# A change to a kernel

A Trainium2 kernel in raw Bass. Each change is traced through the code before it is run; then its result is given, and at the end why.

## The inputs

From the reference program:

~~~python
kernel_name = 'mk_metaformer_d1_conv_nchw256_r2_aac45d'
~~~

The reference program's inputs, by name, type and shape:

~~~text
x: float32 [2, 128, 128, 128]
L0_conv_Wq: float32 [128, 128]
L0_conv_bq: float32 [128]
L0_conv_Wkv: float32 [256, 128]
L0_conv_bkv: float32 [256]
L0_conv_Wproj: float32 [128, 128]
L0_conv_bproj: float32 [128]
L0_conv_bias_table: float32 [225, 8]
L0_ffn_W_gat: float32 [128, 16]
L0_ffn_att_src: float32 [4, 4]
L0_ffn_att_dst: float32 [4, 4]
L0_ffn_b_gat: float32 [16]
L0_ffn_ln_gamma: float32 [16]
L0_ffn_ln_beta: float32 [16]
L0_ffn_W1: float32 [4, 128, 256]
L0_ffn_b1: float32 [4, 256]
L0_ffn_W2: float32 [4, 256, 128]
L0_ffn_b2: float32 [4, 128]
L0_ffn_edge_index: int32 [2, 524288]
~~~

## The kernel

This version passes the check below. Parts that the changes do not touch are left out, as marked.

~~~python
from contextlib import ExitStack
import numpy as np
import concourse.bass as bass
from concourse import mybir
F32 = mybir.dt.float32
BF16 = mybir.dt.bfloat16
I32 = mybir.dt.int32
U32 = mybir.dt.uint32
ALU = mybir.AluOpType
ACT = mybir.ActivationFunctionType
AX = mybir.AxisListType.X
P = 128
C = 128
IMGS, H, W = 2, 128, 128
M = IMGS * H * W
NH, DK, WS, SS = 8, 16, 8, 4
# ... lines 17 to 20 left out
HTOK = STOK // 2
REL = (2 * WS - 1) ** 2
EDGES = 524288
EC = EDGES // P
TC = M // P
MERGED = EDGES + M
GH, NE = 4, 4
GC = GH * NE
ROW = GC + 2 * GH
FF = 256
SRC_BITS = 15
KEY_BASE = 256
U = 64
BIG = 1.0e30
# ... lines 35 to 74 left out
def relative_one_hot():
    co = np.stack(np.meshgrid(np.arange(WS), np.arange(WS), indexing="ij")).reshape(2, -1)
    rel = co[:, :, None] - co[:, None, :] + (WS - 1)
    idx = rel[0] * (2 * WS - 1) + rel[1]
# ... lines 79 to 87 left out
UNROLL = 3
# ... lines 89 to 92 left out
SLOTS = 4
# ... lines 94 to 96 left out
def share(count, slot, first, last):
    def weight(i):
        early = 4 if i == 0 else 1.3 if SLOTS <= i < 2 * SLOTS else 1
        return SLOT_WEIGHT[i % SLOTS] * early
    total = sum(weight(i) for i in range(first, last + 1))
    before = sum(weight(i) for i in range(first, slot))
# ... lines 103 to 112 left out
OPEN = 4
class Done:
    def __init__(self, eng, semaphore, start=0):
        self.eng, self.sem, self.n = eng, semaphore, start
    def step(self, ins):
        ins.then_inc(self.sem, 1)
        self.n += 1
    def settle(self):
        self.eng.wait_ge(self.sem, self.n)
def program(nc, x, wq_t, bq, wkv_t, bkv, wproj_t, bproj, bias_table, w_gat, att_src, att_dst, b_gat, ln_gamma,
            ln_beta, w1, b1, w2, b2, edges, const, rel_hot, out):
    node_rows = nc.dram_tensor("node_rows", (M, ROW), F32, kind="Internal").ap()
    edge_rows = nc.dram_tensor("edge_rows", (MERGED, ROW), F32, kind="Internal").ap()
    x1_dram = nc.dram_tensor("x1_dram", (C, M), F32, kind="Internal").ap()
    xn_dram = nc.dram_tensor("xn_dram", (C, M), F32, kind="Internal").ap()
    line = nc.dram_tensor("line", (MERGED + EDGES,), I32, kind="Internal").ap()
    y_dram = nc.dram_tensor("y_dram", (M // 512, C, NE * 512), F32, kind="Internal").ap()
    gate_dram = nc.dram_tensor("gate_dram", (2, P, P), F32, kind="Internal").ap()
    with ExitStack() as ctx:
        scopes = [ctx]
        def sb(name, shape, dt=F32):
            return scopes[-1].enter_context(nc.sbuf_tensor(name, shape, dt))
        def sem(name):
            return ctx.enter_context(nc.semaphore(name))
        bank = ctx.enter_context(nc.psum_tensor("bank", [P, 8, 512], F32))
        cst = sb("cst", [P, CONST_COLS])
        def con(name):
            return cst[:, CONST[name][0]:CONST[name][1]]
        keys = [sb("key_a", [P, EC + TC]), sb("key_b", [P, EC + TC])]
        dst_f = sb("dst_f", [P, EC + TC + 2])
# ... lines 143 to 156 left out
        turned = sem("turned")
        turned_copy = sem("turned_copy")
        sorted_ = sem("sorted")
        evac = [sem(f"evac{b}") for b in range(2)]
        full = [sem(f"full{b}") for b in range(2)]
        x_loaded = [sem(f"x_loaded{b}") for b in range(UNROLL)]
        rstd_ready = sem("rstd_ready")
        xn_done = sem("xn_done")
        s_full = sem("s_full")
        biased = sem("biased")
        centered = sem("centered")
        exp_ready = sem("exp_ready")
        probs_ready = sem("probs_ready")
        pt_full = [sem(f"pt_full{b}") for b in range(2)]
        pt_evac = [sem(f"pt_evac{b}") for b in range(2)]
        strip_stored = [sem(f"strip_stored{b}") for b in range(UNROLL)]
        strip_saved = sem("strip_saved")
# ... lines 174 to 177 left out
        chunk_step = sem("chunk_step")
# ... lines 179 to 181 left out
        edges_met = sem("edges_met")
# ... lines 183 to 188 left out
        places_stored = sem("places_stored")
        packed_loaded = sem("packed_loaded")
# ... lines 191 to 211 stand in the diff
        chain_turned = sem("chain_turned")
        chain_diff = sem("chain_diff")
# ... lines 214 to 220 left out
        gate_step = sem("gate_step")
# ... lines 222 to 225 left out
        gates_ready = sem("gates_ready")
# ... lines 227 to 231 left out
        spread = sem("spread")
        weighed = sem("weighed")
        fin_ready = sem("fin_ready")
        fin_saved = sem("fin_saved")
# ... lines 236 to 242 stand in the diff
        wq_s = sb("wq_s", [C, C])
        wkv_s = sb("wkv_s", [C, 2 * C])
        wproj_s = sb("wproj_s", [C, C])
        loops_i = sb("loops_i", [P, 2, 32, 8], I32)
# ... lines 247 to 274 left out
        node = [sb(f"node{b}", [P, WS, ROW]) for b in range(UNROLL)]
        scopes.pop()
        stage_b.close()
# ... lines 278 to 291 stand in the diff
        adst_in = sb("adst_in", [P, GH, U + 1])
        adst = sb("adst", [P, GH, U + 1])
# ... lines 294 to 301 stand in the diff
        ends = sb("ends", [P, 2, ROW])
        w1_s = sb("w1_s", [C, NE, FF])
        w2_s = sb("w2_s", [P, NE, 2, C])
        b1_s = sb("b1_s", [P, NE, 2])
        b2_s = sb("b2_s", [C, NE])
        xm = [sb(f"xm{b}", [C, 512]) for b in range(2)]
        hid = scratch_i[:, EC + TC:EC + TC + NE * 2 * 512].bitcast(F32).rearrange("p (k t) -> p k t", t=512)
        yt = [scratch_i[:, 2048 * b:2048 * b + 2048].bitcast(F32).rearrange("p (e t) -> p e t", e=NE)
# ... lines 310 to 355 left out
        def dve_setup(d):
# ... lines 357 to 373 left out
            e.sem_inc(setup_done, 1)
        def make_keys(d):
# ... lines 376 to 378 left out
            base = keys[0][:, 0:EC].bitcast(I32)
# ... lines 380 to 389 left out
            e.sem_inc(keys_made, 1)
# ... lines 391 to 421 left out
        def sort_slot(d, t, q):
            e = d.eng
            at = slot_of(t, q)
# ... lines 425 to 507 left out
        def round_dve(e, t, d, own):
            _, has_n, has_c = has(t)
            par = (t - 2) % UNROLL
            def scores(g):
# ... lines 512 to 518 left out
                sums = bank[:, 0:4, :].rearrange("p (a b) (w x) -> p a (b w) x", a=2, w=4)
# ... lines 520 to 617 left out
        def round_pe(e, t, k, strips, loads, turns=0, across=None, back=None):
            has_m, has_n, has_c = strips
            now, before, last = k, (k - 1) % UNROLL, (k - 2) % UNROLL
# ... lines 621 to 769 left out
        def round_act(e, t, strips, turns=0, across=False, back=False):
            has_m, has_n, has_c = strips
            def copy_transposed(g):
                if not has_c:
                    return
                for wp in range(4):
                    b = wp % 2
                    e.wait_ge(pt_full[b], t * 4 + 2 * g + wp // 2 + 1 + OPEN)
                    e.activation(pt[:, 2 * wp:2 * wp + 2], bank[:, 4 + b, :].rearrange(
                        "p (w h t) -> p w h t", w=2, h=2), ACT.Copy).then_inc(pt_evac[b], 1)
            def copy_attention(g, u):
# ... lines 781 to 783 left out
                e.activation(ot[:, 8 * g:8 * g + 8], bank[:, 6 + u % 2, :].rearrange(
                    "p (w i j) -> p w i j", i=WS, j=WS), ACT.Copy).then_inc(evac[u % 2], 1)
            def centered_copy(n, u0):
                for j in range(2):
# ... lines 788 to 790 left out
                    e.activation(xc[n][:, j], bank[:, 6 + u % 2, :], ACT.Copy).then_inc(evac[u % 2], 1)
            def log_variance(n, u0):
                for j in range(2):
                    u = u0 + j
                    wait_full(e, t, u)
                    e.activation(rstd[n][:, j], bank[:, 6 + u % 2, :], ACT.Ln,
                                 bias=eps[:, n:n + 1]).then_inc(evac[u % 2], 1)
            def inverse_std(n, u0):
                for j in range(2):
                    wait_evac(e, t, u0 + j)
                    e.activation(rstd[n][:, j], rstd[n][:, j], ACT.Exp, scale=-0.5).then_inc(rstd_ready, 1)
            def exponentials(g):
# ... lines 803 to 805 left out
                e.wait_ge(centered, t * 2 + g + 1 + OPEN)
                e.activation(prob[g][:, :, :, :], prob[g][:, :, :, :], ACT.Exp).then_inc(exp_ready, 1)
# ... lines 808 to 824 left out
            if has_n:
                for g in range(2):
# ... lines 827 to 836 left out
                    a.then_inc(evac[g], 1)
# ... lines 838 to 842 left out
            if has_m:
                e.wait_ge(s_full, t * 2 + 2 + OPEN)
                for g in range(2):
# ... lines 846 to 849 left out
                    e.activation(q2[:, wins, 1, :], src, ACT.Identity, bias=vec[:, 5:6],
                                 scale=con("odd")).then_inc(evac[0], 1)
# ... lines 852 to 854 left out
                    e.activation(k2[:, wins, 1, :], src, ACT.Identity, bias=vec[:, 8:9],
                                 scale=con("pair_odd")).then_inc(evac[1], 1)
# ... lines 857 to 859 left out
        def round_pool(e, t, k, strips):
            has_m, has_n, has_c = strips
            now, last = k, (k - 2) % UNROLL
            for j in range(2):
# ... lines 864 to 866 left out
                e.wait_ge(rstd_ready, t * 4 + j + 1 + OPEN)
                if not isinstance(t, int) or t > 0:
                    e.wait_ge(full[1], t * USES - (USES - 6) + OPEN)
# ... lines 870 to 876 left out
                e.tensor_tensor(o[:, :, NWIN - 1, SS:WS], a[:, :, 0:SS], s[:, :, 0:SS],
                                ALU.mult).then_inc(xn_done, 1)
            for j in range(2):
                if not has_c:
                    pass_over(e, xn_done, t * 4 + 2 + j, 1)
                    continue
                e.wait_ge(rstd_ready, t * 4 + 3 + j + OPEN)
                e.wait_ge(strip_saved, t - 3 + OPEN)
# ... lines 885 to 912 stand in the diff
            def own(ins):
                place_n[0] += 1
                ins.then_inc(place_step, 1)
            def settle():
                e.wait_ge(place_step, place_n[0])
            if c == 0:
                e.wait_ge(edges_met, 16 * 3)
                for a, w, o in ((0, EC, 0), (EC + 1, TC, EC)):
                    own(e.tensor_tensor(places[:, o:o + w].bitcast(F32), dst_f[:, a + 1:a + 1 + w],
                                        dst_f[:, a:a + w], ALU.not_equal))
                return
            if c == 1:
                e.wait_ge(ramp_loaded, 16)
                for a, w, o in ((1, EC, 0), (EC + 2, TC, EC)):
                    own(e.tensor_tensor(moved[:, o:o + w].bitcast(F32), moved[:, o:o + w].bitcast(F32),
                                        dst_f[:, a:a + w], ALU.subtract))
                settle()
                own(e.tensor_tensor(places, places.bitcast(F32), moved[:, :].bitcast(F32), ALU.mult))
                return
            if c % 2 == 0 and c <= PLACE_LAST:
                k = c // 2 - 1
                if k:
                    e.wait_ge(moved_loaded, 16 * 2 * k)
                    own(e.tensor_tensor(places, places, moved[:, :], ALU.add))
                settle()
                if k == PLACE_STEPS:
                    e.sem_inc(places_done, 1)
                    return
                own(e.tensor_scalar(moved[:, :], places, k, 1, ALU.logical_shift_right, ALU.bitwise_and))
                settle()
                own(e.tensor_tensor(moved[:, :], moved[:, :], places, ALU.mult))
                settle()
                e.tensor_tensor(places, places, moved[:, :], ALU.subtract).then_inc(moved_made, 1)
                return
            if c == PLACE_LAST + 2:
                e.wait_ge(packed_loaded, 16)
                e.tensor_copy(packed_f[:, :, :], packed_i[:, :, :]).then_inc(packed_ready, 1)
# ... lines 950 to 956 stand in the diff
                e.dma_start(line[0:EDGES].rearrange("(p f) -> p f", p=P), moved[:, 0:EC]).then_inc(moved_stored, 16)
                e.dma_start(line[EDGES:MERGED].rearrange("(p f) -> p f", p=P), moved[:, EC:]
                            ).then_inc(moved_stored, 16)
            elif c % 2 and 3 <= c < PLACE_LAST:
# ... lines 961 to 971 left out
            elif c == PLACE_LAST + 1:
                e.wait_ge(places_stored, 16)
                e.dma_start(packed_i[:, :, :], line[1:1 + M].rearrange("(a h l) -> h a l", h=P, l=P)
                            ).then_inc(packed_loaded, 16)
# ... lines 976 to 1083 stand in the diff
            return dst_f[:, 1:2] if n == 0 else dst_f[:, EC + 2:EC + 3]
        def dve_run_rows(d):
            e = d.eng
            for n, (a, w) in enumerate(((1, EC), (EC + 2, TC))):
                d.step(e.tensor_scalar(run_flag[:, 0:w], dst_f[:, a:a + w], first_dst(n), None, ALU.is_equal))
                d.settle()
                d.step(e.tensor_reduce(run_len[:, n:n + 1], run_flag[:, 0:w], AX, ALU.add))
                d.settle()
            d.step(e.tensor_tensor(row_i[:, :], run_len[:, :], con("row_base"), ALU.add))
        def dve_join(d):
# ... lines 1094 to 1104 left out
            e.sem_inc(chain_ready, 1)
# ... lines 1106 to 1123 left out
            e.sem_inc(chain_diff, 1)
# ... lines 1125 to 1134 left out
            e.sem_inc(chain_ready, 1)
# ... lines 1136 to 1146 left out
            e.sem_inc(chain_diff, 1)
# ... lines 1148 to 1156 left out
            e.sem_inc(runs_joined, 1)
        def pe_join(e):
# ... lines 1159 to 1164 left out
            for n in range(2):
                for k in range(2):
                    t = e.transpose(bank[:, 2, 20 * (2 * n + k):20 * (2 * n + k) + 20],
                                    joined[:, k, P * n:P * n + P], con("ident")[0:20, 0:20])
            t.then_inc(chain_turned, 1)
        def act_join(e):
            e.wait_ge(chain_diff, 1)
            e.activation(ck[:, 3:5, 1:], ck[:, 3:5, 1:], ACT.Exp).then_inc(chain_exp, 1)
# ... lines 1173 to 1179 stand in the diff
                                     ).then_inc(run_got, 16)
            e.wait_ge(run_got, 32)
            e.wait_ge(runs_joined, 1)
            e.wait_ge(ends_done, 1)
            for n in range(2):
                e.indirect_dma_start(edge_rows, bass.IndirectOffsetOnAxis(ap=row_i[:, n:n + 1].bitcast(U32), axis=0),
                                     at_run[:, n, :], None).then_inc(run_put, 16)
            e.wait_ge(run_put, 32)
        DVE_D = 21
        gate_n = [0]
        def gates_dve(e, g, par, got_count, part):
            base = g * DVE_D
            def own(ins):
                gate_n[0] += 1
                ins.then_inc(gate_step, 1)
            def settle():
                e.wait_ge(gate_step, base + gate_n[0] + OPEN)
# ... lines 1197 to 1200 left out
            if part == 0:
# ... lines 1202 to 1221 left out
                e.tensor_reduce(s1[:, 2], sc[:, 2], AX, ALU.add).then_inc(gate_asks, 1)
# ... lines 1223 to 1242 left out
                own(e.tensor_tensor(sc[:, 2], sc[:, 1], con("earlier").unsqueeze(1).broadcast_to(wide), ALU.mult))
            else:
# ... lines 1245 to 1257 left out
                e.tensor_tensor(gates[par][:, :, :], s4[:, 5], each(s1[:, 7], nar), ALU.mult).then_inc(gates_ready, 1)
        def group_dve(e, g, par, i, more):
            for k in range(QUADS):
                b = k % DEEP
                n = g * QUADS + k
                e.wait_ge(spread, n + 1 + OPEN)
                e.wait_ge(yo_loaded[b], g * (32 * QUADS // DEEP) + 32 * (k // DEEP + 1))
                half = 4 * (k % 2)
                e.tensor_tensor(yo[b][:, 0:NE, :], yo[b][:, 0:NE, :], bank[:, half:half + 4, :],
                                ALU.mult).then_inc(weighed, 1)
                e.wait_ge(weighed, n + 1 + OPEN)
                e.wait_ge(fin_saved, n - DEEP + 1 + OPEN)
                e.tensor_reduce(fin[b][:, :], yo[b][:, :, :].rearrange("c e t -> c t e"), AX,
                                ALU.add).then_inc(fin_ready, 1)
                if more and k in (1, 3, 5):
                    gates_dve(e, g + 1, 1 - par, i + 1 + par, k // 2)
        def turn_gates_pe(e, g, par):
            e.wait_ge(gates_ready, g + 1 + OPEN)
            e.transpose(bank[:, 4, 0:P], gates[par][:, :, :].rearrange("p n e -> p (n e)"), con("ident")
                        ).then_inc(gates_turned, 1)
        def group_pe(e, g, par, more):
            for k in range(QUADS):
# ... lines 1280 to 1290 left out
                m.then_inc(spread, 1)
        def gates_act(e, g, part):
            if part == 0:
                e.wait_ge(gate_asks, g + 1 + OPEN)
                e.activation(s1[:, 3], s1[:, 2], ACT.Ln, bias=eps[:, 1:2], scale=1.0 / GC).then_inc(gate_std, 1)
                e.wait_ge(gate_std, g * 2 + 1 + OPEN)
                e.activation(s1[:, 3], s1[:, 3], ACT.Exp, scale=-0.5).then_inc(gate_std, 1)
            else:
                e.wait_ge(gate_asks2, g + 1 + OPEN)
                e.activation(s4[:, 3], s4[:, 3], ACT.Exp, scale=1.0 / GH).then_inc(gate_exp, 1)
        def share_gates(e, g, par):
            e.wait_ge(gates_turned, g + 1)
            e.activation(turned_gates[:, :], bank[:, 4, 0:P], ACT.Copy).then_inc(gates_copied, 1)
# ... lines 1304 to 1312 left out
        def group_pool(e, g, par, i):
            e.wait_ge(gates_ready, g - 1 + OPEN)
            e.tensor_copy(idx_d[par][:, :], end_i[:, bass.ds(g * 32, 32)]).then_inc(idx_d_ready, 1)
            e.wait_ge(idx_d_ready, g + 1 + OPEN)
            e.sem_inc(idx_taken, 1)
            for j in range(32):
                e.indirect_dma_start(got[par][:, j, :], None, edge_rows,
                                     bass.IndirectOffsetOnAxis(ap=idx_d[par][:, j:j + 1].bitcast(U32), axis=0)
# ... lines 1321 to 1327 stand in the diff
            own = Done(e, dve_own)
            e.wait_ge(loaded, 16 * N_LOADS)
# ... lines 1330 to 1334 left out
            finish_sort(d)
            destinations(d)
# ... lines 1337 to 1353 stand in the diff
            for part in range(3):
                gates_dve(e, 0, 0, 1, part)
            with e.Fori(0, GROUPS // 2 - 1) as i:
                for par in range(2):
                    group_dve(e, i * 2 + par, par, i, True)
            for g in range(GROUPS - 2, GROUPS):
# ... lines 1360 to 1366 stand in the diff
                if t == 1:
                    e.wait_ge(setup_done, 1)
                round_pe(e, t, t, has(t), 1)
            with e.Fori(0, (FIRST_TURN - FIRST_ALL) // UNROLL) as i:
# ... lines 1371 to 1378 left out
                                 turns + k, **keyed)
            for t in range(STRIPS, ROUNDS):
# ... lines 1381 to 1393 stand in the diff
            with e.Fori(0, GROUPS // 2 - 1) as i:
                for par in range(2):
                    group_pe(e, i * 2 + par, par, True)
            for g in range(GROUPS - 2, GROUPS):
# ... lines 1398 to 1404 stand in the diff
            e.wait_ge(setup_done, 1)
            for t in range(FIRST_ALL):
# ... lines 1407 to 1409 left out
            with e.Fori(FIRST_ALL, FIRST_TURN) as t:
# ... lines 1411 to 1417 left out
                round_act(e, t, has(t))
            turn_tail_act(e)
# ... lines 1420 to 1431 stand in the diff
                gates_act(e, 0, part)
            share_gates(e, 0, 0)
            with e.Fori(0, GROUPS // 2 - 1) as i:
# ... lines 1435 to 1438 left out
        def _(e):
            for t in (xn_done, idx_ready, idx_d_ready):
                e.sem_inc(t, OPEN)
# ... lines 1442 to 1452 left out
            e.wait_ge(strip_saved, STRIPS + OPEN)
            e.wait_ge(sorted_, 1)
# ... lines 1455 to 1470 stand in the diff
                (cst[:, :], const[:, 0:CONST_COLS]),
                (hot[:, 0, :], rel_hot[0:P, :]), (hot[0:rest, 1, :], rel_hot[P:REL, :]),
                (table_s[:, 0, :], bias_table[0:P, :]), (table_s[0:rest, 1, :], bias_table[P:REL, :]),
                (wq_s[:, :], wq_t), (wkv_s[:, :], wkv_t), (wproj_s[:, :], wproj_t),
                (vec[:, 0:1], bq.unsqueeze(1)), (vec[:, 1:2], bkv[0:C].unsqueeze(1)),
                (vec[:, 2:3], bkv[C:2 * C].unsqueeze(1)), (vec[:, 3:4], bproj.unsqueeze(1)),
# ... lines 1477 to 1501 left out
            def finish_strip(s, par, stores, more):
# ... lines 1503 to 1509 left out
                for j in range(2):
# ... lines 1511 to 1513 left out
                    at = bass.ds(n * W, HTOK)
# ... lines 1515 to 1518 left out
                    e.dma_start(nodes[:, bass.ds(n, 4), :], node[par][:, rws, :]).then_inc(strip_stored[par], 16)
                e.wait_ge(strip_stored[par], stores * 96)
                e.sem_inc(strip_saved, 1)
# ... lines 1522 to 1529 left out
            for dst, src in ((w1_s[:, :, :], w1.rearrange("e c f -> c e f")),
                             (w2_s[:, :, 0, :], w2[:, 0:P, :].rearrange("e f c -> f e c")),
                             (w2_s[:, :, 1, :], w2[:, P:FF, :].rearrange("e f c -> f e c")),
                             (b1_s[:, :, :].rearrange("p e k -> p (e k)"), b1),
                             *((b2_s[:, ex:ex + 1], b2[ex].unsqueeze(1)) for ex in range(NE))):
# ... lines 1535 to 1560 stand in the diff
            e.dma_start(dst_f[0:1, EC + 1:EC + 2], dst_f[P - 1:P, EC:EC + 1]).then_inc(edges_met, 16)
            e.wait_ge(line_cleared, 1)
# ... lines 1563 to 1580 stand in the diff
                e.dma_start(yo[b][:, NE, :], x1_dram[:, bass.ds(t * 512, 512)]).then_inc(yo_loaded[b], 16)
            def store_quad(t, b):
                e.wait_ge(fin_ready, t + 1 + OPEN)
                e.dma_start(ov[:, bass.ds(t // 32, 1), bass.ds((t % 32) * 512, 512)].rearrange("c b t -> c (b t)"),
# ... lines 1585 to 1589 left out
            with e.Fori(0, GROUPS * QUADS // DEEP - 1) as q:
                for b in range(DEEP):
# ... lines 1592 to 1594 left out
                    e.sem_inc(fin_saved, 1)
# ... lines 1596 to 1634 left out
~~~

## The check

Each version is built for the chip and then run in the instruction-level simulator with its race detector on. The run must end, and the outputs must be finite and agree with the reference within bounds. A version can fail by a data race, a semaphore race, a deadlock, NaN or inf, wrong values, a read of memory that it has not written, or a refusal by the build. The simulator fills memory that was never written with NaN and refuses most reads of bytes that still belong to an earlier tile. The race detector takes semaphore waits and drains, with what follows from them, as order. Queue order serves between TensorE's matmuls and transposes, except in the row-tile case below; on another engine it does not order a compute instruction's write after an earlier compute instruction's read, whatever the distance. It also counts as data races, when nothing orders them, two engines on one PSUM bank and 32-partition quadrant, reads included; two matmuls from different row tiles of one tiling mode into one bank and quadrant; and two Pool instructions in which different Q7 cores both read or both write the same 16 partitions, the cores being counted from each operand's start partition. A wait on an engine's compute instruction covers its earlier compute instructions. Most reads of SBUF or PSUM bytes last written under another tensor's name are refused, padding included.

## Change 1, to the kernel above

~~~diff
--- before.py
+++ after.py
@@ -191,21 +191,19 @@
         packed_ready = sem("packed_ready")
         packed_turned = sem("packed_turned")
         ends_done = sem("ends_done")
-        y_full = [sem(f"y_full{b}") for b in range(2)]
-        y_evac = [sem(f"y_evac{b}") for b in range(2)]
-        y_stored = sem("y_stored")
-        y_saved = sem("y_saved")
+        y_full = sem("y_full")
+        y_evac = sem("y_evac")
+        y_stored = [sem(f"y_stored{b}") for b in range(2)]
         up_full = sem("up_full")
         hidden = sem("hidden")
         first_got = sem("first_got")
         idx_ready = sem("idx_ready")
-        gathered = [sem(f"gathered{b}") for b in range(2)]
+        gathered = [sem(f"gathered{b}") for b in range(4)]
         diff_ready = sem("diff_ready")
         weights_ready = sem("weights_ready")
         edge_used = sem("edge_used")
         rows_done = sem("rows_done")
-        rows_stored = sem("rows_stored")
-        rows_saved = sem("rows_saved")
+        rows_stored = [sem(f"rows_stored{b}") for b in range(2)]
         experts_loaded = sem("experts_loaded")
         xm_loaded = [sem(f"xm_loaded{b}") for b in range(2)]
         chain_ready = sem("chain_ready")
@@ -236,7 +234,6 @@
         out_stored = [sem(f"out_stored{b}") for b in range(DEEP)]
         scratch_i = sb("scratch_i", [P, 2 * (EC + TC)], I32)
         edge_i = scratch_i[:, 0:2 * EC].rearrange("p (a f) -> p a f", a=2)
-        run_flag = scratch_i[:, 0:EC].bitcast(F32)
         first_row_i = sb("first_row_i", [P, 2], I32)
         end_i = sb("end_i", [P, 256], I32)
         bias = sb("bias", [P, 4, NH // 2, L])
@@ -278,14 +275,15 @@
         stage_c = ExitStack()
         scopes.append(stage_c)
         gath = [sb(f"gath{b}", [P, U, ROW]) for b in range(2)]
-        idx = [sb(f"idx{b}", [P, U], I32) for b in range(2)]
+        idx = [sb(f"idx{b}", [P, U], I32) for b in range(4)]
         places = keys[0][:, :].bitcast(I32)
         moved = sb("moved", [P, EC + TC], I32)
+        run_flag = moved[:, 0:EC].bitcast(F32)
         packed_i = sb("packed_i", [P, 2, P], I32)
         packed_f = sb("packed_f", [P, 2, P])
         keep4 = bank[:, 6, 0:GH * (U + 1)].rearrange("p (h j) -> p h j", h=GH)
         leaky = bank[:, 7, 0:GH * (U + 1)].rearrange("p (h j) -> p h j", h=GH)
-        new4 = bank[:, 7, GH * U:2 * GH * U].rearrange("p (h j) -> p h j", h=GH)
+        new4 = bank[:, 5, 256:256 + GH * U].rearrange("p (h j) -> p h j", h=GH)
         fall = new4
         decay, weight_p = keep4, leaky
         mask4 = sb("mask4", [P, GH, U + 1])
@@ -294,8 +292,8 @@
         logit = sb("logit", [P, GH, U + 1])
         run_max = sb("run_max", [P, GH, U + 1])
         diff = sb("diff", [P, 2, GH, U + 1])
-        weight = sb("weight", [P, GH, U + 1])
-        terms = sb("terms", [P, NE, GH, U + 1])
+        summed = sb("summed", [P, 1 + NE, GH, U + 1])
+        weight, terms = summed[:, 0], summed[:, 1:]
         sums = sb("sums", [P, 1 + NE, GH, U + 1])
         first = [sb(f"first{n}", [P, ROW]) for n in range(2)]
         rows = [sb(f"rows{b}", [P, U, ROW]) for b in range(2)]
@@ -885,28 +883,36 @@
                 e.tensor_tensor(x2[last][:, 4 * j:4 * j + 4, :].rearrange("c i w -> c (i w)"), xc[1][:, j],
                                 rstd[1][:, j], ALU.mult).then_inc(xn_done, 1)
         EPIECE = EC // U
-        PLACED = 48
         TPIECE = TC // U
+        CHUNKS = EPIECE + TPIECE
+        UNITS = EPIECE * NE
+        FIRST_UNITS = 16
+        def units(c):
+            if c == 0:
+                return 0, FIRST_UNITS
+            a = FIRST_UNITS + 4 * min(c - 1, 42) + 3 * max(c - 43, 0)
+            return min(a, UNITS), min(a + (4 if c <= 42 else 3), UNITS)
+        assert units(CHUNKS - 1) == (UNITS, UNITS)
         def piece_start(d, n):
             e = d.eng
             if n == 0:
                 e.wait_ge(first_got, 32)
                 d.step(e.memset(keep4[:, :, 0:1], 0.0))
                 d.step(e.memset(mask4[:, :, 0:1], -BIG))
-            d.settle()
             if n:
-                e.wait_ge(rows_done, (EPIECE if n == 1 else EPIECE + TPIECE) + OPEN)
+                e.wait_ge(rows_done, EPIECE if n == 1 else CHUNKS)
                 d.step(e.tensor_copy(ends[:, n - 1, 0:20].rearrange("p (q o) -> p q o", o=1),
                                      sums[:, :, :, U:U + 1].rearrange("p q h o -> p (q h) o")))
                 d.step(e.tensor_copy(ends[:, n - 1, 20:24].rearrange("p (q o) -> p q o", o=1),
                                      run_max[:, :, U:U + 1]))
-                d.settle()
             if n < 2:
-                d.step(e.tensor_copy(adst[:, :, U:U + 1], first[n][:, GC + GH:ROW].unsqueeze(2)))
-                d.step(e.memset(run_max[:, :, U:U + 1], -BIG))
-                d.step(e.memset(sums[:, :, :, U:U + 1], 0.0))
-        DVE_C = 19
+                d.step(e.tensor_copy(adst_in[:, :, 0:1], first[n][:, GC + GH:ROW].unsqueeze(2)))
+                d.step(e.memset(leaky[:, :, 0:1], -BIG))
+                d.step(e.memset(summed[:, :, :, 0:1], 0.0))
+            d.settle()
+        DVE_C = 11
         PLACE_STEPS = 20
+        RUN_ROWS_AT = 50
         PLACE_LAST = 2 * PLACE_STEPS + 2
         place_n = [0]
         def place_dve(e, c):
@@ -950,7 +956,7 @@
                 return
             if c == PLACE_LAST + 4:
                 e.wait_ge(packed_turned, 1)
-                e.tensor_tensor(end_i[:, :], bank[:, 4, 0:256], con("next_base"), ALU.add).then_inc(ends_done, 1)
+                e.tensor_tensor(end_i[:, :], bank[:, 5, 0:256], con("next_base"), ALU.add).then_inc(ends_done, 1)
         def place_sp(e, c):
             if c % 2 == 0 and 2 <= c < PLACE_LAST:
                 e.wait_ge(moved_made, c // 2)
@@ -976,108 +982,119 @@
         def place_pe(e):
             e.wait_ge(packed_ready, 1)
             for a in range(2):
-                t = e.transpose(bank[:, 4, P * a:P * a + P], packed_f[:, a, :], con("ident"))
+                t = e.transpose(bank[:, 5, P * a:P * a + P], packed_f[:, a, :], con("ident"))
             t.then_inc(packed_turned, 1)
-        def chunk_dve(e, c, par, i, at, experts, places_at=None):
+        def runs_dve(e, c):
+            col = c * U + (c >= EPIECE)
+            now = dst_f[:, col + 1:col + 1 + U].unsqueeze(1).broadcast_to([P, GH, U])
+            before = dst_f[:, col:col + U].unsqueeze(1).broadcast_to([P, GH, U])
             base = c * DVE_C
-            col, pad = at
-            step = [0]
+            e.wait_ge(chunk_step, base + OPEN)
+            e.tensor_tensor(new4, now, before, ALU.not_equal).then_inc(chunk_step, 1)
+            e.tensor_tensor(keep4[:, :, 1:], now, before, ALU.is_equal).then_inc(chunk_step, 1)
+            e.wait_ge(chunk_step, base + 2 + OPEN)
+            e.tensor_scalar(mask4[:, :, 1:], keep4[:, :, 1:], -1.0, BIG, ALU.add, ALU.mult).then_inc(chunk_step, 1)
+        def scans_dve(e, c):
+            base = c * DVE_C
+            step = [3]
             def own(ins):
                 step[0] += 1
                 ins.then_inc(chunk_step, 1)
             def settle():
                 e.wait_ge(chunk_step, base + step[0] + OPEN)
-            if places_at is not None:
-                place_dve(e, places_at)
-            if experts:
-                for ex in range(NE):
-                    b = ex % 2
-                    e.wait_ge(y_full[b], c * 2 + ex // 2 + 1 + OPEN)
-                    e.wait_ge(y_saved, c - 1 + OPEN)
-                    e.tensor_scalar(yt[par][:, ex, :], bank[:, 2 + b, :], b2_s[:, ex:ex + 1], None,
-                                    ALU.add).then_inc(y_evac[b], 1)
-            now = dst_f[:, bass.ds(col + pad + 1, U)].unsqueeze(1).broadcast_to([P, GH, U])
-            before = dst_f[:, bass.ds(col + pad, U)].unsqueeze(1).broadcast_to([P, GH, U])
-            own(e.tensor_tensor(new4, now, before, ALU.not_equal))
-            own(e.tensor_tensor(keep4[:, :, 1:], now, before, ALU.is_equal))
+            e.wait_ge(gathered[c % 4], (c // 4 + 1) * (16 * U))
             settle()
-            own(e.tensor_scalar(mask4[:, :, 1:], keep4[:, :, 1:], -1.0, BIG, ALU.add, ALU.mult))
-            own(e.tensor_copy(adst_in[:, :, 0:1], adst[:, :, U:U + 1]))
-            e.wait_ge(gathered[par], (i + 1) * (16 * U))
-            g = gath[par][:, :, :].rearrange("p j r -> p r j")
+            g = gath[c % 2][:, :, :].rearrange("p j r -> p r j")
             own(e.tensor_tensor(adst_in[:, :, 1:], new4, g[:, GC + GH:ROW], ALU.mult))
+            if c:
+                e.wait_ge(rows_done, c)
             settle()
             own(e.tensor_tensor_scan(flat(adst), flat(keep4), flat(adst_in), 0.0, ALU.mult, ALU.add))
             settle()
             own(e.tensor_tensor(logit[:, :, 1:], adst[:, :, 1:], g[:, GC:GC + GH], ALU.add))
             settle()
             own(e.scalar_tensor_tensor(leaky[:, :, 1:], logit[:, :, 1:], 0.2, logit[:, :, 1:], ALU.mult, ALU.max))
-            own(e.tensor_copy(leaky[:, :, 0:1], run_max[:, :, U:U + 1]))
-            e.wait_ge(rows_done, c + OPEN)
             settle()
             own(e.tensor_tensor_scan(flat(run_max), flat(mask4), flat(leaky), 0.0, ALU.add, ALU.max))
             settle()
             own(e.tensor_tensor(diff[:, 1, :, 1:], leaky[:, :, 1:], run_max[:, :, 1:], ALU.subtract))
-            settle()
             own(e.tensor_tensor(fall, run_max[:, :, 0:U], mask4[:, :, 1:], ALU.add))
             settle()
             e.tensor_tensor(diff[:, 0, :, 1:], fall, run_max[:, :, 1:],
                             ALU.subtract).then_inc(diff_ready, 1)
-            own(e.tensor_copy(weight[:, :, 0:1], sums[:, 0, :, U:U + 1]))
-            own(e.tensor_copy(terms[:, :, :, 0:1], sums[:, 1:, :, U:U + 1]))
-            e.wait_ge(weights_ready, c + 1 + OPEN)
+            e.wait_ge(weights_ready, c + 1)
             e.tensor_tensor(terms[:, :, :, 1:], weight_p[:, :, 1:].unsqueeze(1).broadcast_to([P, NE, GH, U]),
                             g[:, 0:GC].rearrange("p (h e) j -> p e h j", e=NE), ALU.mult).then_inc(edge_used, 1)
             e.wait_ge(edge_used, c + 1 + OPEN)
-            settle()
-            for q in range(1 + NE):
-                data = flat(weight) if q == 0 else flat3(terms[:, q - 1])
-                own(e.tensor_tensor_scan(flat3(sums[:, q]), flat(decay), data, 0.0, ALU.mult, ALU.add))
-            settle()
+            for q in range(NE):
+                e.tensor_tensor_scan(flat3(sums[:, q]), flat(decay), flat3(summed[:, q]), 0.0, ALU.mult, ALU.add)
+            own(e.tensor_tensor_scan(flat3(sums[:, NE]), flat(decay), flat3(summed[:, NE]), 0.0, ALU.mult, ALU.add))
             assert step[0] == DVE_C, step[0]
+        def unit_dve(e, u):
+            q, ex = divmod(u, NE)
+            e.wait_ge(y_full, u + 1)
+            if ex == 0 and q >= 2:
+                e.wait_ge(y_stored[q % 2], q // 2 * 16)
+            e.tensor_scalar(yt[q % 2][:, ex, :], bank[:, 2 + u % 3, :], b2_s[:, ex:ex + 1], None,
+                            ALU.add).then_inc(y_evac, 1)
         def flat(t):
             return t[:, :, :].rearrange("p h j -> p (h j)")
         def flat3(a):
             return a.rearrange("p h j -> p (h j)")
-        def chunk_pe(e, c, par, i):
-            e.wait_ge(xm_loaded[par], (i + 1) * 16)
-            for k in range(2 * NE):
-                e.wait_ge(hidden, c * 8 + k - 1 + OPEN)
-                e.matmul(bank[:, k % 2, :], w1_s[:, k // 2, P * (k % 2):P * (k % 2) + P], xm[par][:, :],
+        def unit_up_pe(e, u):
+            q, ex = divmod(u, NE)
+            if ex == 0:
+                e.wait_ge(xm_loaded[q % 2], (q // 2 + 1) * 16)
+            for k in range(2):
+                if u:
+                    e.wait_ge(hidden, 2 * u - 1 + k)
+                e.matmul(bank[:, k, :], w1_s[:, ex, P * k:P * k + P], xm[q % 2][:, :],
                          start=True, stop=True).then_inc(up_full, 1)
-            e.wait_ge(hidden, c * 8 + 8 + OPEN)
-            for ex in range(NE):
-                b = ex % 2
-                e.wait_ge(y_evac[b], c * 2 + ex // 2 + OPEN)
-                for k in range(2):
-                    m = e.matmul(bank[:, 2 + b, :], w2_s[:, ex, k, :], hid[:, 2 * ex + k, :],
-                                 start=k == 0, stop=k == 1)
-                m.then_inc(y_full[b], 1)
-        def chunk_act(e, c, par, i, experts):
-            if experts:
-                e.wait_ge(y_full[1], c * 2 + OPEN)
-                for k in range(2 * NE):
-                    e.wait_ge(up_full, c * 8 + k + 1 + OPEN)
-                    e.activation(hid[:, k, :], bank[:, k % 2, :], ACT.Gelu,
-                                 bias=b1_s[:, k // 2, k % 2:k % 2 + 1]).then_inc(hidden, 1)
-            e.wait_ge(diff_ready, c + 1 + OPEN)
+        def unit_down_pe(e, u):
+            q, ex = divmod(u, NE)
+            e.wait_ge(hidden, 2 * u + 2)
+            if u >= 3:
+                e.wait_ge(y_evac, u - 2)
+            for k in range(2):
+                m = e.matmul(bank[:, 2 + u % 3, :], w2_s[:, ex, k, :], hid[:, 2 * ex + k, :],
+                             start=k == 0, stop=k == 1)
+            m.then_inc(y_full, 1)
+        def unit_act(e, u):
+            q, ex = divmod(u, NE)
+            if u >= NE:
+                e.wait_ge(y_full, u - NE + 1)
+            for k in range(2):
+                e.wait_ge(up_full, 2 * u + k + 1)
+                e.activation(hid[:, 2 * ex + k, :], bank[:, k, :], ACT.Gelu,
+                             bias=b1_s[:, ex, k:k + 1]).then_inc(hidden, 1)
+        def weights_act(e, c):
+            e.wait_ge(diff_ready, c + 1)
             e.activation(decay[:, :, 1:], diff[:, 0, :, 1:], ACT.Exp)
             e.activation(weight_p[:, :, 1:], diff[:, 1, :, 1:], ACT.Exp)
             e.activation(weight[:, :, 1:], diff[:, 1, :, 1:], ACT.Exp).then_inc(weights_ready, 1)
+        def rows_act(e, c):
             e.wait_ge(chunk_step, c * DVE_C + DVE_C + OPEN)
-            e.wait_ge(rows_saved, c - 1 + OPEN)
-            rw = rows[par][:, :, :].rearrange("p j r -> p r j")
+            if c >= 2:
+                e.wait_ge(rows_stored[c % 2], c // 2 * 16)
+            rw = rows[c % 2][:, :, :].rearrange("p j r -> p r j")
             e.activation(rw[:, 0:20], sums[:, :, :, 1:].rearrange("p q h j -> p (q h) j"), ACT.Copy)
-            e.activation(rw[:, 20:24], run_max[:, :, 1:], ACT.Copy).then_inc(rows_done, 1)
-        def chunk_pool(e, c, par, i, col):
+            e.activation(rw[:, 20:24], run_max[:, :, 1:], ACT.Copy)
+            e.activation(adst_in[:, :, 0:1], adst[:, :, U:U + 1], ACT.Copy)
+            e.activation(leaky[:, :, 0:1], run_max[:, :, U:U + 1], ACT.Copy)
+            e.activation(summed[:, :, :, 0:1].rearrange("p q h o -> p (q h) o"),
+                         sums[:, :, :, U:U + 1].rearrange("p q h o -> p (q h) o"), ACT.Copy).then_inc(rows_done, 1)
+        def take_idx(e, b, col):
+            e.tensor_copy(idx[b][:, :], keys[1][:, bass.ds(col, U)].bitcast(I32)).then_inc(idx_ready, 1)
+        def chunk_pool(e, c, k, more):
             e.wait_ge(edge_used, c - 1 + OPEN)
-            e.tensor_copy(idx[par][:, :], keys[1][:, bass.ds(col, U)].bitcast(I32)).then_inc(idx_ready, 1)
             e.wait_ge(idx_ready, c + 1 + OPEN)
             e.sem_inc(idx_taken, 1)
             for j in range(U):
-                e.indirect_dma_start(gath[par][:, j, :], None, node_rows,
-                                     bass.IndirectOffsetOnAxis(ap=idx[par][:, j:j + 1].bitcast(U32), axis=0)
-                                     ).then_inc(gathered[par], 16)
+                e.indirect_dma_start(gath[k % 2][:, j, :], None, node_rows,
+                                     bass.IndirectOffsetOnAxis(ap=idx[k][:, j:j + 1].bitcast(U32), axis=0)
+                                     ).then_inc(gathered[k], 16)
+                if more and j == U // 2:
+                    take_idx(e, (k + 1) % 4, (c + 1) * U)
         def last_dst(n):
             return dst_f[:, EC:EC + 1] if n == 0 else dst_f[:, EC + TC + 1:]
         def first_dst(n):
@@ -1173,7 +1190,8 @@
             e.wait_ge(chain_diff, 2)
             e.activation(jw[:, 1:3], jw[:, 1:3], ACT.Exp).then_inc(chain_exp, 1)
         def pool_join(e):
-            e.wait_ge(rows_saved, EPIECE + TPIECE + OPEN)
+            for b in range(2):
+                e.wait_ge(rows_stored[b], CHUNKS // 2 * 16)
             for n in range(2):
                 e.indirect_dma_start(at_run[:, n, :], None, edge_rows,
                                      bass.IndirectOffsetOnAxis(ap=row_i[:, n:n + 1].bitcast(U32), axis=0)
@@ -1321,7 +1339,7 @@
                                      ).then_inc(got_landed[par], 16)
         @block.vector
         def _(e):
-            for t in (biased, centered, probs_ready, chunk_step, diff_ready, edge_used, *y_evac, gate_step, gates_ready, fin_ready,
+            for t in (biased, centered, probs_ready, chunk_step, edge_used, gate_step, gates_ready, fin_ready,
                       gate_asks, gate_asks2, turn_asked, node_done, weighed):
                 e.sem_inc(t, OPEN)
             d = Done(e, key_step)
@@ -1337,17 +1355,25 @@
             j = Done(e, join_step)
             e.wait_ge(strip_saved, STRIPS + OPEN)
             e.memset(moved[:, 0:EC], 0).then_inc(line_cleared, 1)
-            dve_run_rows(j)
             piece_start(j, 0)
-            for c in range(PLACED):
-                chunk_dve(e, c, c % 2, c // 2, (c * U, 0), True, c)
-            with e.Fori(PLACED // 2, EPIECE // 2) as i:
-                for par in range(2):
-                    chunk_dve(e, i * 2 + par, par, i, ((i * 2 + par) * U, 0), True)
-            piece_start(j, 1)
-            with e.Fori(EPIECE // 2, (EPIECE + TPIECE) // 2) as i:
-                for par in range(2):
-                    chunk_dve(e, i * 2 + par, par, i, ((i * 2 + par) * U, 1), False)
+            e.wait_ge(edges_met, 16 * 3)
+            runs_dve(e, 0)
+            for c in range(CHUNKS):
+                if c == 0:
+                    place_dve(e, c)
+                    for u in range(*units(c)):
+                        unit_dve(e, u)
+                if c == EPIECE:
+                    piece_start(j, 1)
+                scans_dve(e, c)
+                if c + 1 < CHUNKS:
+                    runs_dve(e, c + 1)
+                if c:
+                    place_dve(e, c)
+                    for u in range(*units(c)):
+                        unit_dve(e, u)
+                if c == RUN_ROWS_AT:
+                    dve_run_rows(j)
             piece_start(j, 2)
             dve_join(j)
             e.tensor_copy(choose[:, :, :], con("ident")[0:NE, 0:NE].unsqueeze(2).broadcast_to([NE, NE, P]))
@@ -1360,7 +1386,7 @@
                 group_dve(e, g, g % 2, g // 2, g < GROUPS - 1)
         @block.tensor
         def _(e):
-            for t in (*full, s_full, *pt_full, turned, up_full, *y_full, spread):
+            for t in (*full, s_full, *pt_full, turned, spread):
                 e.sem_inc(t, OPEN)
             pe_setup(e)
             for t in range(FIRST_ALL):
@@ -1381,13 +1407,13 @@
                 round_pe(e, t, t % UNROLL, has(t), None, 2 * LEVELS)
             turn_tail_pe(e, t)
             e.wait_ge(experts_loaded, 16 * (4 + NE))
-            with e.Fori(0, PLACED // 2 - 1) as i:
-                for par in range(2):
-                    chunk_pe(e, i * 2 + par, par, i)
-            place_pe(e)
-            with e.Fori(PLACED // 2 - 1, EPIECE // 2) as i:
-                for par in range(2):
-                    chunk_pe(e, i * 2 + par, par, i)
+            unit_up_pe(e, 0)
+            for u in range(UNITS):
+                if u + 1 < UNITS:
+                    unit_up_pe(e, u + 1)
+                unit_down_pe(e, u)
+                if u == units(PLACE_LAST + 3)[0]:
+                    place_pe(e)
             pe_join(e)
             turn_gates_pe(e, 0, 0)
             e.wait_ge(gates_copied, 1)
@@ -1398,7 +1424,7 @@
                 group_pe(e, g, g % 2, g < GROUPS - 1)
         @block.scalar
         def _(e):
-            for t in (*evac, exp_ready, *pt_evac, rstd_ready, turned_copy, hidden, weights_ready, rows_done,
+            for t in (*evac, exp_ready, *pt_evac, rstd_ready, turned_copy,
                       gate_std, gate_exp):
                 e.sem_inc(t, OPEN)
             e.preload_act_table_set("natural_log_exp_and_others")
@@ -1420,12 +1446,17 @@
             e.wait_ge(strip_saved, STRIPS + OPEN)
             e.wait_ge(experts_loaded, 16 * (4 + NE))
             e.wait_ge(dst_ready, 1)
-            with e.Fori(0, EPIECE // 2) as i:
-                for par in range(2):
-                    chunk_act(e, i * 2 + par, par, i, True)
-            with e.Fori(EPIECE // 2, (EPIECE + TPIECE) // 2) as i:
-                for par in range(2):
-                    chunk_act(e, i * 2 + par, par, i, False)
+            for c in range(CHUNKS):
+                a, b = units(c)
+                early, middle = (b, b) if c == 0 else (min(a + 1, b), min(a + 2, b))
+                for u in range(a, early):
+                    unit_act(e, u)
+                weights_act(e, c)
+                for u in range(early, middle):
+                    unit_act(e, u)
+                rows_act(e, c)
+                for u in range(middle, b):
+                    unit_act(e, u)
             e.preload_act_table_set("natural_log_exp_and_others")
             act_join(e)
             for part in range(2):
@@ -1455,16 +1486,19 @@
             for n in range(2):
                 e.indirect_dma_start(first[n][:, :], None, node_rows, bass.IndirectOffsetOnAxis(
                     ap=first_row_i[:, n:n + 1].bitcast(U32), axis=0)).then_inc(first_got, 16)
-            with e.Fori(0, (EPIECE + TPIECE) // 2) as i:
-                for par in range(2):
-                    chunk_pool(e, i * 2 + par, par, i, (i * 2 + par) * U)
+            take_idx(e, 0, 0)
+            with e.Fori(0, CHUNKS // 4 - 1) as i:
+                for k in range(4):
+                    chunk_pool(e, i * 4 + k, k, True)
+            for c in range(CHUNKS - 4, CHUNKS):
+                chunk_pool(e, c, c % 4, c + 1 < CHUNKS)
             pool_join(e)
             with e.Fori(0, GROUPS // 2) as i:
                 for par in range(2):
                     group_pool(e, i * 2 + par, par, i)
         @block.sync
         def _(e):
-            for t in (strip_saved, y_saved, rows_saved, fin_saved):
+            for t in (strip_saved, fin_saved):
                 e.sem_inc(t, OPEN)
             rest = REL - P
             loads = (
@@ -1535,26 +1569,26 @@
                 e.dma_start(dst, src).then_inc(experts_loaded, 16)
             main = edge_rows[0:EDGES, :].rearrange("(p f) r -> p f r", p=P)
             tail = edge_rows[EDGES:MERGED, :].rearrange("(p f) r -> p f r", p=P)
-            def load_tokens(c, par):
-                e.dma_start(xm[par][:, :], xn_dram[:, bass.ds(c * 512, 512)]).then_inc(xm_loaded[par], 16)
-            def chunk_sp(c, par, i, piece, col, experts, more):
-                if more:
-                    e.wait_ge(up_full, c * 8 + 8 + OPEN)
-                    load_tokens(c + 2, par)
-                if experts:
-                    e.wait_ge(y_evac[0], c * 2 + 2 + OPEN)
-                    e.wait_ge(y_evac[1], c * 2 + 2 + OPEN)
-                    e.dma_start(y_dram[bass.ds(c, 1)].rearrange("h c (e t) -> (h c) e t", e=NE), yt[par][:, :, :]
-                                ).then_inc(y_stored, 16)
-                e.wait_ge(rows_done, c + 1 + OPEN)
-                e.dma_start(piece[:, bass.ds(col, U), :], rows[par][:, :, :]).then_inc(rows_stored, 16)
-                if experts:
-                    e.wait_ge(y_stored, (c + 1) * 16)
-                    e.sem_inc(y_saved, 1)
-                e.wait_ge(rows_stored, (c + 1) * 16)
-                e.sem_inc(rows_saved, 1)
-            load_tokens(0, 0)
-            load_tokens(1, 1)
+            def load_tokens(q):
+                e.dma_start(xm[q % 2][:, :], xn_dram[:, q * 512:q * 512 + 512]).then_inc(xm_loaded[q % 2], 16)
+            def units_sp(e, c):
+                a, b = units(c)
+                for u in range(a, b):
+                    q, ex = divmod(u, NE)
+                    if ex < NE - 1:
+                        continue
+                    if q + 2 < EPIECE:
+                        e.wait_ge(up_full, 2 * u + 2)
+                        load_tokens(q + 2)
+                    e.wait_ge(y_evac, u + 1)
+                    e.dma_start(y_dram[q].rearrange("c (e t) -> c e t", e=NE), yt[q % 2][:, :, :]
+                                ).then_inc(y_stored[q % 2], 16)
+            def rows_sp(e, c):
+                piece, col = (main, c * U) if c < EPIECE else (tail, (c - EPIECE) * U)
+                e.wait_ge(rows_done, c + 1)
+                e.dma_start(piece[:, col:col + U, :], rows[c % 2][:, :, :]).then_inc(rows_stored[c % 2], 16)
+            load_tokens(0)
+            load_tokens(1)
             e.wait_ge(dst_ready, 1)
             e.dma_start(dst_f[1:P, 0:1], dst_f[0:P - 1, EC:EC + 1]).then_inc(edges_met, 16)
             e.dma_start(dst_f[1:P, EC + 1:EC + 2], dst_f[0:P - 1, EC + TC + 1:]).then_inc(edges_met, 16)
@@ -1563,18 +1597,15 @@
             e.dma_start(line[MERGED:].rearrange("(p f) -> p f", p=P), moved[:, 0:EC]).then_inc(zeros_stored, 16)
             e.wait_ge(zeros_stored, 16)
             e.dma_start(moved[:, :].bitcast(F32), const[:, CONST_COLS:]).then_inc(ramp_loaded, 16)
-            for c in range(PLACED):
+            for c in range(CHUNKS):
+                if c == 0:
+                    units_sp(e, c)
+                rows_sp(e, c)
                 place_sp(e, c)
-                chunk_sp(c, c % 2, c // 2, main, c * U, True, True)
-            with e.Fori(PLACED // 2, EPIECE // 2 - 1) as i:
-                for par in range(2):
-                    chunk_sp(i * 2 + par, par, i, main, (i * 2 + par) * U, True, True)
-            for par in range(2):
-                c = EPIECE - 2 + par
-                chunk_sp(c, par, c // 2, main, c * U, True, False)
-            with e.Fori(EPIECE // 2, (EPIECE + TPIECE) // 2) as i:
-                for par in range(2):
-                    chunk_sp(i * 2 + par, par, i, tail, (i * 2 + par - EPIECE) * U, False, False)
+                if c:
+                    units_sp(e, c)
+            for b in range(2):
+                e.wait_ge(y_stored[b], EPIECE // 2 * 16)
             def load_quad(t, b):
                 e.dma_start(yo[b][:, 0:NE, :], y_dram[bass.ds(t, 1)].rearrange("h c (e t) -> (h c) e t", e=NE)
                             ).then_inc(yo_loaded[b], 16)
~~~

### Trace

1. Hunks in order.
 - Semaphores: `y_full`, `y_evac` become single; `y_stored`, `rows_stored` become pairs; `gathered` becomes four; `y_saved`, `rows_saved` go.
 - `run_flag` moves from `scratch_i` to `moved`.
 - `idx` has four buffers. `new4`/`fall` move from bank 7 to `bank[:, 5, 256:512]`.
 - `weight` and `terms` become views of `summed`.
 - `units(c)`, `piece_start`, DVE_C = 11.
 - Place transposes and their reader move from bank 4 to `bank[:, 5, 0:256]`.
 - The chunk functions split into `runs_dve`, `scans_dve`, `unit_*`, `weights_act`, `rows_act`; `take_idx` is one chunk ahead.
 - `pool_join` waits on `rows_stored`. The engine programs, OPEN lists and SP loop follow.

2. Constants. M = 32768, EC = 4096, TC = 256, U = 64, so EPIECE = 64, TPIECE = 4, CHUNKS = 68, UNITS = 256. `units(0)` = 0..16; `units(1)` = 16..20; `units(43)` starts at 184; `units(44)` = 187..190; `units(45)` = 190..193; `units(66)` = 253..256; `units(67)` is empty. All 256 units are covered once.

3. Does DVE_C = 11 hold? `runs_dve` increments three times. In `scans_dve`, `own` marks adst_in, the adst scan, logit, leaky, the run_max scan, diff 1, fall and the last sums scan: eight. 3 + 8 = 11, and `step = [3]` agrees with the assert. The next `runs_dve` waits `base + OPEN` = 11(c+1) + 4, so the scans that read `decay` are over before `keep4` is rewritten.

4. Can ACT and DVE meet in banks 6 and 7? `weights_act` writes `decay` (6) and `weight_p` (7) after `diff_ready`; DVE next waits `weights_ready`. `rows_act` writes `leaky[:, :, 0:1]` (7) after chunk_step reaches 11(c+1) + 4; at that time DVE may be in `runs_dve(c+1)`, which touches banks 5 and 6, and in the first multiply, which reads bank 5. Before anything in bank 7 it passes `e.wait_ge(rows_done, c)`. That explains why `new4` left bank 7, and these two banks are clean.

5. Expert banks: up in 0 and 1, down in `2 + u % 3`. PE waits `hidden` 2u-1+k before reusing an up bank, ACT being done with it. For down, unit 3 waits `y_evac` 1, which is unit 0 evacuated from bank 2. Unit 190 waits 188. Banks 2 to 4 are guarded by `y_full` and `y_evac`.

6. Counts on DMA semaphores. `y_stored[q % 2]` before q = 2 asks 16, for q = 63 asks 31*16; the next store on that semaphore comes after the evacuation that follows the wait. `rows_stored` is alike, with c // 2 earlier stores. `gathered[c % 4]` asks (c // 4 + 1) * 1024. Pool at chunk c waits edge_used for chunks up to c-2, the last users of `gath[k % 2]`; `take_idx` then overwrites an index buffer last used by chunk c-3, whose gathers have landed. No mix-up of counts.

7. Start-up order: ACT runs units 0..15 before `weights_act(0)`, DVE evacuates 16 units before `scans_dve(0)`, SP does `units_sp(0)` before `rows_sp(0)`. DVE unit 8 needs store 0, which SP issues at y_evac 4. No cycle is visible.

8. Bank 5 now has two tenants. PE writes columns 0:256 in `place_pe`; DVE writes and reads columns 256:512 as `new4` and `fall` for every chunk. Disjoint columns do not help: the Trainium skill's PSUM page makes the conflict unit the bank and 32-partition quadrant, and says that accesses at disjoint columns collide too. Both touch all 128 partitions. So is `place_pe` ordered against every DVE bank 5 access?

9. When does `place_pe` run? PLACE_LAST = 42, so DVE increments `packed_ready` in `place_dve(e, 44)`, after `scans_dve(44)` and `runs_dve(45)`. PE reaches it at `u == units(PLACE_LAST + 3)[0]` = 190, after `unit_up_pe(191)` and `unit_down_pe(190)`. The transposes' own wait is `packed_ready` 1. Everything in bank 5 up to `runs_dve(45)` is ordered before them.

10. What does DVE do next? It evacuates units 187, 188, 189, the last waiting `y_full` 190, which `unit_down_pe(189)` gives. Then iteration 45 starts `scans_dve(45)`: `own(e.tensor_tensor(adst_in[:, :, 1:], new4, ...))` reads bank 5, `own(e.tensor_tensor(fall, ...))` writes it, and the `diff[:, 0]` subtract reads it. Then `runs_dve(46)` writes `new4` again.

11. Does some wait in that stretch stand for the transposes having finished? `gathered` comes from Pool's DMAs; `rows_done` 45 comes from `rows_act(44)`, before ACT's unit 190; `weights_ready` 46 follows ACT's `unit_act(190)`, which waits `up_full` 382, an earlier matmul than the transposes. None implies `place_pe`. The first DVE wait that covers it is `y_full` 192 for unit 191, from `unit_down_pe(191)`, after `runs_dve(46)`; `packed_turned` is awaited only in `place_dve(e, 46)`.

12. Does the opposite order exist, PE waiting for scans 45? Up to its transposes PE needs `hidden` 382, that is `unit_act(190)`. For c = 45, `early` = 191, so ACT does unit 190 before `weights_act(45)`, the first ACT step that waits on `diff_ready` 46. `unit_act(190)` needs only `y_full` 187 and `up_full`. `y_evac` 188 is met in iteration 44. PE owes nothing to scans 45.

13. So the two transposes into bank 5 and the DVE accesses of `scans_dve(45)` and `runs_dve(46)` have no order in either direction, on the same bank and all four quadrants. A detector working by semaphore order reports them whatever the timing.

14. Remaining places. `run_flag` in `moved` is used at c = 50, after `place_dve` 46 and after `places_stored` fed `packed_loaded`; the last `moved` subtract and loads are earlier. `hid` at column 4352 to 8448 and `yt` at 0 to 4096 of `scratch_i` stay apart. `piece_start(j, 1)` waits `rows_done` 64 before touching column 0 of `leaky`, `adst_in` and `summed`. The omitted parts of `place_sp` and the joins cannot be judged.

15. Weighing: the counts and the other banks close. The bank 5 sharing does not close and holds on every schedule, so a PSUM bank conflict reported as a data race at chunk 45 is the forecast.

Verdict before the run: it fails with a data race (chance of passing: 6 in 100).

### Result

The version failed with a data race.

~~~text
PsumBankConflict: PSUM bank conflict (core 0): DVE READ(bank) and the earlier PE WRITE(bank) both use PSUM bank 5, partitions 0-31, and nothing orders them: the earlier instruction is PE instruction #7363 and engine DVE is only synchronized with PE instructions through #7357.
Prior Instruction I-11300 :  PE Matmult out=[dt.float32@bank_set+2688:[[4096, 128], [1, 128]]] in=[dt.float32@cst_set:[[927, 128], [1, 128]], dt.float32@packed_f_set+128:[[256, 128], [1, 128]]] start_tensor_calc=True stop_tensor_calc=True is_transpose=True tile_size=(128, 128) tile_position=(0, 0)  update:S[packed_turned]++1
Current Instruction I-4521 : DVE TensorTensor wait:S[chunk_step]>=502 out=[dt.float32@adst_in_set+1:[[260, 128], [65, 4], [1, 64]]] in=[dt.float32@bank_set+2816:[[4096, 128], [1, 256]], dt.float32@gath1_set+20:[[1536, 128], [1, 4], [24, 64]]] op=AluOpType.mult  update:S[chunk_step]++1
~~~

## Trying a fix

Steps 10 and 11 found it: 2688 is the second transpose, PE #7363; 2816 is `new4`; 502 is 45·11+3+4, so `scans_dve(45)`. Synchronization ends at #7357. DVE must await `packed_turned` there; inside `place_dve(e, 44)` that wait would deadlock on `y_evac` 188.

~~~diff
--- before.py
+++ after.py
@@ -1366,4 +1366,6 @@
                 if c == EPIECE:
                     piece_start(j, 1)
+                if c == PLACE_LAST + 3:
+                    e.wait_ge(packed_turned, 1)
                 scans_dve(e, c)
                 if c + 1 < CHUNKS:
~~~

The wait covers both transposes before DVE touches bank 5 again, and `packed_ready` already orders the earlier accesses. No cycle appears: unit 187 is evacuated in iteration 44, and ACT runs unit 190 before `weights_act(45)`. The remaining risk lies after chunk 45: the joins, and SP, which no longer waits for the last `rows_stored` before loading `yo`, whose allocation is left out. Success is the likelier outcome. Chance of passing: 80 in 100.

The patched version passed the check.

The run confirms that waiting for `packed_turned` before `scans_dve(45)` removes the race without a deadlock; the patched version was not run on a chip. The patch cures the fault: the wait stands at DVE's first later use of bank 5. The same wait in `place_dve(e, 46)` adds no order, as before the patch, when `y_full` 192 already covered the transposes there. The concern over `yo` rested on left-out lines; the run shows no failure there.

## Why change 1 failed

The rule is the one on the Trainium skill's PSUM page: two engines may not access one bank and 32-partition quadrant at once, reads included, and disjoint columns do not help, so a semaphore wait has to cover the other engine's instruction.

Before the change separate banks protected these lines: the transposes used bank 4, apart from `new4` in bank 7 and from the expert banks 0 to 3. A chip raises `PSUM_COLLISION` and can spoil data if the accesses overlap in time.

The trace in hindsight. The forecast was right. Step 11 decided it: none of DVE's waits in `scans_dve(45)` stands for the transposes. Step 12, which ruled out the reverse order, also bears on the repair: PE can reach the transposes without scans 45, so DVE can wait for them there. Step 14 left the omitted parts of `place_sp` and the joins open. The race stopped the first run; the patched version, which keeps those lines, shows no failure there.

To carry over. When a scratch tile moves to another PSUM bank, list every engine's accesses to that whole bank, whatever the columns, and for each pair from two engines that share a 32-partition quadrant find the semaphore wait that covers the other instruction, also when the other tenant runs only once.
